# A change to a kernel

A Trainium2 kernel in raw Bass. Each change is traced through the code before it is run; then its result is given, and at the end why.

## The inputs

From the reference program:

~~~python
kernel_name = 'mk_xattn_seq_d4_seqx_r4_0c6d8c'
~~~

The reference program's inputs, by name, type and shape:

~~~text
x: float32 [2, 1024, 256]
ctx_1024: float32 [2, 77, 256]
mask_1xS2_bf0: bool [1, 77]
L0_xattn_norm1_scale: float32 [256]
L0_xattn_norm2_scale: float32 [256]
L0_xattn_Wq: float32 [256, 256]
L0_xattn_bq: float32 [256]
L0_xattn_Wk: float32 [256, 256]
L0_xattn_bk: float32 [256]
L0_xattn_Wv: float32 [256, 256]
L0_xattn_bv: float32 [256]
L0_xattn_Wz: float32 [256, 256]
L0_xattn_bz: float32 [256]
L0_xattn_Wgz: float32 [256, 256]
L0_xattn_bgz: float32 [256]
L0_xattn_Wgh: float32 [256, 256]
L0_xattn_bgh: float32 [256]
L0_xattn_Wg1: float32 [256, 64]
L0_xattn_bg1: float32 [64]
L0_xattn_Wg2: float32 [64, 256]
L0_xattn_bg2: float32 [256]
L0_xattn_Wgc1: float32 [256, 64]
L0_xattn_bgc1: float32 [64]
L0_xattn_Wgc2: float32 [64, 256]
L0_xattn_bgc2: float32 [256]
L0_xattn_Awq: float32 [256, 256]
L0_xattn_abq: float32 [256]
L0_xattn_Awk: float32 [256, 256]
L0_xattn_abk: float32 [256]
L0_xattn_Awv: float32 [256, 256]
L0_xattn_abv: float32 [256]
L0_xattn_Awo: float32 [256, 256]
L0_xattn_abo: float32 [256]
L0_xattn_Wf1: float32 [256, 1024]
L0_xattn_bf1: float32 [1024]
L0_xattn_Wf2: float32 [1024, 256]
L0_xattn_bf2: float32 [256]
L1_xattn_norm1_w: float32 [256]
L1_xattn_norm1_b: float32 [256]
L1_xattn_norm2_w: float32 [256]
L1_xattn_norm2_b: float32 [256]
L1_xattn_norm3_w: float32 [256]
L1_xattn_norm3_b: float32 [256]
L1_xattn_gamma1: float32 [256]
L1_xattn_gamma2: float32 [256]
L1_xattn_fc1_w: float32 [4, 256]
L1_xattn_fc1_b: float32 [4]
L1_xattn_fc2_w: float32 [256, 4]
L1_xattn_fc2_b: float32 [256]
L2_xattn_Wq: float32 [256, 256]
L2_xattn_bq: float32 [256]
L2_xattn_Wk: float32 [256, 256]
L2_xattn_bk: float32 [256]
L2_xattn_Wv: float32 [256, 256]
L2_xattn_bv: float32 [256]
L2_xattn_Wo: float32 [256, 256]
L2_xattn_ln_gamma: float32 [256]
L2_xattn_ln_beta: float32 [256]
L3_xattn_m_norm_w: float32 [256]
L3_xattn_in_proj_w: float32 [256, 1288]
L3_xattn_conv_w: float32 [768, 4]
L3_xattn_conv_b: float32 [768]
L3_xattn_dt_bias: float32 [8]
L3_xattn_A_log: float32 [8]
L3_xattn_D_skip: float32 [8]
L3_xattn_gnorm_w: float32 [512]
L3_xattn_out_proj_w: float32 [512, 256]
L3_xattn_ca_ln_w: float32 [256]
L3_xattn_ca_ln_b: float32 [256]
L3_xattn_Wq: float32 [256, 256]
L3_xattn_Wk: float32 [256, 256]
L3_xattn_Wv: float32 [256, 256]
L3_xattn_Wo: float32 [256, 256]
~~~

## The kernel

This version passes the check below. Parts that the changes do not touch are left out, as marked.

~~~python
from contextlib import ExitStack
import numpy as np
import concourse.bass as bass
from concourse import mybir
F32 = mybir.dt.float32
BF16 = mybir.dt.bfloat16
I32 = mybir.dt.int32
U8 = mybir.dt.uint8
ALU = mybir.AluOpType
ACT = mybir.ActivationFunctionType
AX = mybir.AxisListType
P = 128
B, S, D, M = 2, 1024, 256, 77
DC = D // P
T = 512
J = S // T
SUB = T // P
SLOTS = 8
ROWC = -(-SLOTS * M // P)
HALF = 4 * M
DI, DS, HM, PD = 512, 128, 8, 64
XBC = (DI + 2 * DS) // P
TAPS = 4
SWEEPS_BF, SWEEPS_F = 2, 3
FALLBACK_TEST = ALU.is_lt
TOL = 2.0 ** -20
def layout():
    vec, at = {}, 0
# ... lines 29 to 51 left out
CONST = {"ident": (0, 128), "mean": (128, 256), "last": (256, 384),
         "future": (396, 524), "ones": (524, 652), "eps6": (652, 653), "eps5": (653, 654), "neg": (660, 661), "sel": (661, 665), "half": (665, 667), "head": (667, 675), "row": (675, 678), "same": (678, 806), "copy": (806, 934)}
NCONST = 934
# ... lines 55 to 57 left out
    def put(name, v):
        c[:, CONST[name][0]:CONST[name][1]] = v
# ... lines 60 to 79 left out
def xattn_stack_kernel(nc, xT, ctxT, mask, maskc, vecs, m0, m1, m2, rows6, consts, outT):
    vcol, nvec, mats, sizes = layout()
    with ExitStack() as ctx:
        def sb(name, shape, dt=F32):
            return ctx.enter_context(nc.sbuf_tensor(name, shape, dt))
        sems = {}
        SHARED = (
# ... lines 87 to 103 left out
            (("p1", 16), ("g7_mm0", 8)),
            (("rep_mm", 8), ("g7_mm1", 8)),
            (("mn", 16), ("s70", 8)),
            (("us", 4), ("s71", 8)),
            (("ys", 4), ("yr0", 8)),
            (("p2", 32), ("yr1", 8)),
# ... lines 110 to 114 left out
            (("p2e", 32), ("iev1", 10 * J)),
            (("o6_mm", 4 * B), ("dm_mm0", 8)),
# ... lines 117 to 127 left out
        before, home = {}, {}
# ... lines 129 to 133 left out
        STARTED = {"vector": ("opg", "x1", "x3", "y", "xh")}
# ... lines 135 to 137 left out
        def begin(eng, engine):
            for name in STARTED[engine]:
                eng.sem_inc(sem(name), 1)
        def sem(name):
            name = home.get(name, name)
            if name not in sems:
                sems[name] = ctx.enter_context(nc.semaphore(name))
            return sems[name]
        def after(name, n):
            return sem(name), n + before.get(name, 0)
        X = sb("X", [P, DC, B, S])
        CX = sb("CX", [P, DC, B * M])
        CN = sb("CN", [P, NCONST])
        VC = sb("VC", [P, nvec])
        WA = sb("WA", [P, sizes[0]])
        WB = sb("WB", [P, sizes[2]])
        KB = sb("KB", [P, B * S])
        VB = sb("VB", [P, B * 12 * P])
        KF = sb("KF", [P, 2, 2, B, M])
        VS = sb("VS", [M, 2, B, D])
        CB = sb("CB", [P, 32])
        MX = sb("MX", [P, B, 2, SLOTS])
        IR = sb("IR", [P, B * J, SUB])
        RS = sb("RS", [P, B, 2, SLOTS])
        ARENA = 26640
        AR = sb("AR", [P, ARENA])
        ps = ctx.enter_context(nc.psum_tensor("ps", [P, 8, 512], F32))
        def cn(name, rows=P):
            return CN[0:rows, CONST[name][0]:CONST[name][1]]
        def v(name, k=0):
            return VC[:, vcol[name][0] + k:vcol[name][0] + k + 1]
        def w(name, chunks):
            which, lo, hi = mats[name]
            return (WA, WA, WB)[which][:, lo:hi].rearrange("p (c n) -> p c n", c=chunks)
        class Carver:
            def __init__(self, at=0):
                self.at = at
            def take(self, *shape, parts=P):
                n = int(np.prod(shape))
                a = AR[0:parts, self.at:self.at + n]
                self.at += n
                assert self.at <= ARENA, self.at
                if len(shape) == 1:
                    return a
                names = "abcdef"[:len(shape)]
                pat = "p (" + " ".join(names) + ") -> p " + " ".join(names)
                return a.rearrange(pat, **{k: s for k, s in zip(names[:-1], shape[:-1])})
        c1 = Carver()
        XN = c1.take(DC, B, S)
        H = c1.take(DC, B, J, T + 1)
        lower = c1.at
        Z = c1.take(DC, B, S)
        ZG = c1.take(DC, B, S)
        OPG = c1.take(DC, B, S)
        sweeps_at = c1.at
        UG = [[c1.take(T) for _ in range(DC)] for _ in range(B)]
        GZ = [[c1.take(T) for _ in range(DC)] for _ in range(B)]
        AA = [[c1.take(T) for _ in range(DC)] for _ in range(B)]
        HB = VB[:, 0:DC * B * J * (T + 2) // 2].bitcast(BF16).rearrange(
            "p (c b j s) -> p c b j s", c=DC, b=B, j=J)
        WGB = KB[:, 0:DC * D // 2].bitcast(BF16).rearrange(
            "p (c n) -> p c n", c=DC)
        OKC = sb("OKC", [P, 8])
        TOT = sb("TOT", [1, 4])
        FLAG = sb("FLAG", [1, 4], I32)
        UX = sb("UX", [P, 4, DC, B])
        c1b = Carver(sweeps_at)
        SQ = [c1b.take(DC, T) for _ in range(B)]
        RT = [c1b.take(T) for _ in range(B)]
        GG = [c1b.take(T) for _ in range(B)]
        UNITS = range(B * J)
# ... lines 209 to 211 left out
        GB = [c1c.take(DC, T) for _ in range(B)]
        assert c1c.at <= lower
        c3 = Carver(lower)
        QS = [c3.take(DC, T) for _ in range(B)]
        PX = [c3.take(8 * T + 256) for _ in range(B)]
        PT = [a[:, 0:6 * T].rearrange("p (k t) -> p k t", k=6) for a in PX]
        ST = [c3.take(DC, T) for _ in range(B)]
        PF = [[a[:, 6 * T + k * ROWC * P:6 * T + (k + 1) * ROWC * P] for k in range(2)] for a in PX]
        PTX = [a[0:M, 0:8 * T].rearrange("m (s r t) -> m s r t", s=2, r=4) for a in PX]
        MXP = [VB[:, b * 1024:b * 1024 + T].rearrange("p (s n) -> p s n", s=SUB) for b in range(B)]
        MXT = [VB[:, b * 1024 + T:b * 1024 + 2 * T] for b in range(B)]
        PR = [[PF[b][k][:, 0:SLOTS * M].rearrange("p (h m) -> p h m", h=SLOTS) for k in range(2)] for b in range(B)]
        XC = [c3.take(DC, T) for _ in range(B)]
        RTB = [c3.take(T) for _ in range(B)]
        FH = [[QS[b][:, k, :] if k < 2 else PT[b][:, k - 2, :] for k in range(8)] for b in range(B)]
        KEPT = sb("KEPT", [P, DC * B * M + 2 * D + 2 * P + B * 32])
        NXS = KEPT[:, 0:DC * B * M].rearrange("p (c n) -> p c n", c=DC)
        ECA, ECB = (KEPT[:, DC * B * M + k * D:DC * B * M + (k + 1) * D] for k in range(2))
        G6, GS = (KEPT[:, DC * B * M + 2 * D + k * P:DC * B * M + 2 * D + (k + 1) * P] for k in range(2))
        NF = KEPT[0:M, DC * B * M + 2 * D + 2 * P:].rearrange("m (b n) -> m b n", b=B)
        c4 = Carver(DC * B * S)
        R6 = c4.take(5, D)
        CXC = c4.take(DC, B * M)
        CSQ = c4.take(DC, B * M)
        CRT = c4.take(B * M)
# ... lines 237 to 243 left out
        U5 = c4r.take(T)
        WU = c4r.take(T)
        VR = c4r.take(T)
        U6 = c4r.take(T)
        UTK = c4r.take(SUB, P)
        USR = c4r.take(B, S)
        YSR = c4r.take(B, S)
        MN = c4r.take(B, SUB * J)
        assert c4r.at <= lower
        PE1 = [PX[k // 4][:, (k % 4) * T:(k % 4 + 1) * T] for k in range(8)]
        O6 = [[PX[b][:, (4 + h) * T:(5 + h) * T] for h in range(2)] for b in range(B)]
        RD = [[XC[b][:, h, :] for h in range(2)] for b in range(B)]
        MX4 = VB[:, 0:J * SUB * P].rearrange("p (t n) -> p t n", n=P)
# ... lines 257 to 260 left out
        XBW = XBC * (T + TAPS - 1)
        xb = [c7.take(XBW) for _ in range(B)]
        XB = [a.rearrange("p (c n) -> p c n", c=XBC) for a in xb]
        CV = [c7.take(XBC, T) for _ in range(B)]
        ZF = [c7.take(4, T) for _ in range(B)]
        ef = [c7.take(4 * T) for _ in range(B)]
        EF = [a.rearrange("p (c t) -> p c t", c=4) for a in ef]
        XN3 = [c7.take(DC, T) for _ in range(B)] + [KB[:, k * DC * T:(k + 1) * DC * T].rearrange("p (c t) -> p c t", c=DC) for k in range(B)]
        STATE = [c7.take(DI) for _ in range(B)]
        RN = [c7.take(T) for _ in range(B)]
        BT = [c7.take(P) for _ in range(B)]
        HIST = [c7.take(XBC, TAPS - 1) for _ in range(B)]
        IDB = c7.take(P // 2).bitcast(BF16)
        FUTB = c7.take(P // 2).bitcast(BF16)
# ... lines 275 to 277 left out
        DM = [xb[b][:, 0:1024].rearrange("p (h n) -> p h n", h=HM) for b in range(B)]
        DTX, WX, SE, YT = ([xb[b][:, k:k + 512] for b in range(B)] for k in (1024, 1536, 2048, 2560))
        LAM, ETR, DTR, LR = (ef[0][:, k * T:(k + 1) * T] for k in range(4))
        WR, RR = (ef[1][:, k * T:(k + 1) * T] for k in range(2))
        PARTL = [ef[1][:, 2 * T + k * T // 2:2 * T + (k + 1) * T // 2].bitcast(BF16) for k in range(3)]
        DTM, WM, EEN = (VB[:, k * T:(k + 1) * T].rearrange("p (s n) -> p s n", s=SUB) for k in range(3))
        LP = [VB[:, 3 * T + q * T // 2:3 * T + (q + 1) * T // 2].bitcast(BF16) for q in UNITS]
        D8 = VB[:, 5 * T:6 * T].bitcast(BF16).rearrange("p (h n) -> p h n", h=HM)
        TOT6 = sb("TOT6", [P, 2])
        MKU = sb("MKU", [P, -(-M // 4)], I32)
        MKC = sb("MKC", [P, 1], I32)
        ONE2 = sb("ONE2", [M, 2, 32])
        ONEP = {p: (CN[0:M, CONST["ones"][0]:CONST["ones"][0] + 32],) for p in ("a0", "a3")}
        ONEP["a2"] = (ONE2[:, 0, :], ONE2[:, 1, :])
        KEEP = sb("KEEP", [P, M])
        NEG3 = sb("NEG3", [P, HALF], BF16)
        ONESB = sb("ONESB", [P, P], BF16)
        class Chain:
            PER = 160
            def __init__(self, eng, name):
                self.eng, self.sem, self.base, self.n, self.j = eng, sem(name), 0, 0, 0
            def link(self, ins):
                self.n += 1
                ins.then_inc(self.sem, 1)
                self.eng.wait_ge(self.sem, self.j * self.PER + (self.base + self.n))
            def enter(self, j):
                self.base += self.n
                self.n, self.j = 0, j
            def turn(self):
                assert self.n < self.PER, self.n
                self.eng.sem_inc(self.sem, self.PER - self.n)
            def leave(self, trips):
                self.base += self.PER * trips
                self.n, self.j = 0, 0
        def mm(out, lhsT, rhs, first=True, last=True):
            return nc.tensor.matmul(out, lhsT, rhs, start=first, stop=last)
        def nk(j, per, k):
            return j * per + (k + 1)
        def n2(j, b):
            return nk(j, B, b)
        def tj(j):
            return bass.ds(j * T, T)
        def feat(w_, c, mo):
            return w_[:, c, mo * P:(mo + 1) * P]
        def bc(a, n, axis):
            a = a.unsqueeze(axis)
            shape = list(a.shape)
            shape[axis] = n
            return a.broadcast_to(shape)
        def bank(b, k):
            return ps[:, 4 * b + k, :]
        def bank1(q, k):
            return ps[:, 2 * q + k, :]
        def part_of(q):
            return q % B, slice(q // B * T, (q // B + 1) * T)
        def rows(q):
            return slice(32 * q, 32 * q + 32)
        BS = range(B)
        vidx = {"CQb": 0, "gcb": 2, "zgb": 3, "xob": 5, "q3b": 7, "A": 9, "negm": 10, "xb2": 11}
        def cb(name, k=0):
            return CB[:, vidx[name] + k:vidx[name] + k + 1]
        CQ = w("WqT", 2)
        CG = w("WkT", 2)
        NORMS = {"r1": 0, "r2": B * J, "l1": 2 * B * J, "x3": 3 * B * J, "r3": 4 * B * J, "l3": 5 * B * J}
        CENTRED = {"l1": 0, "x3": B * J, "l3": 2 * B * J}
        RT_OF = {"r1": RTR1, "r2": RTB, "l1": RT1, "x3": RTB, "r3": RT7, "l3": RTB}
        LAYER = {"a0": 0, "a2": 1, "a3": 2}
        SETS = {"a0": 0, "a2": 2 * B * J, "a3": 6 * B * J}
        CHUNKS = {"a0": 0, "a2": 4 * J, "a3": 8 * J}
        KEYS = {"a0": 0, "a2": 2, "a3": 6}
        PARTS = {"a0": 1, "a2": 2, "a3": 1}
        def norm_pe(pe, p, j, sq, mean, units=BS, at=bank, meanwhile=None):
            if mean:
                for b in units:
                    pe.wait_ge(*after("norm_sum", CENTRED[p] + n2(j, b)))
                    mm(at(b, 0), cn("mean"), sq[b][:, 0, :]).then_inc(sem("norm_mean"), 1)
            if meanwhile:
                meanwhile(0)
                meanwhile(1)
            for b in units:
                pe.wait_ge(*after("norm_sqs", NORMS[p] + n2(j, b)))
                mm(at(b, 1), cn("mean"), sq[b][:, 0, :]).then_inc(sem("norm_ms"), 1)
        def norm_act(act, p, j, src, sq, eps, mean, xc=None, units=BS, at=bank):
            for b in units:
                if mean:
                    act.wait_ge(*after("norm_xc", CENTRED[p] + n2(j, b)))
                nc.scalar.activation(sq[b][:, :, :], xc[b] if mean else src(b), ACT.Square).then_inc(sem("norm_sq"), 1)
            nc.scalar.preload_act_table_set("natural_log_exp_and_others")
            for b in units:
                rt = RT_OF[p][b]
                act.wait_ge(*after("norm_ms", NORMS[p] + n2(j, b)))
                nc.scalar.activation(rt, at(b, 1), ACT.Ln, bias=cn(eps)).then_inc(sem("norm_ln"), 1)
                act.wait_ge(*after("norm_ln", NORMS[p] + n2(j, b)))
                nc.scalar.activation(rt, rt, ACT.Exp, scale=-0.5).then_inc(sem("norm_rt"), 1)
# ... lines 372 to 384 left out
        K_BANK, V_BANK = {"a0": 2, "a2": 6, "a3": 0}, {"a0": 6, "a2": 5, "a3": 2}
        def keys_pe(pe, p, wk):
            for g in range(2):
                for c in range(DC):
                    last = mm(ps[:, K_BANK[p] + g, 0:B * M], feat(wk, c, g), CX[:, c, :], c == 0, c == DC - 1)
                last.then_inc(sem("kv_kp"), 1)
        def values_pe(pe, p, wv):
            for b in BS:
                for c in range(DC):
                    last = mm(ps[0:M, V_BANK[p], b * D:(b + 1) * D], CX[:, c, b * M:(b + 1) * M], wv[:, c, :], c == 0, c == DC - 1)
            last.then_inc(sem("kv_vp"), 1)
        def prep_act(act, p):
            act.wait_ge(*after("kv_vp", LAYER[p] + 1))
            if PARTS[p] == 1:
                nc.scalar.activation(VS[:, 0, :, :].rearrange("m b n -> m (b n)"), ps[0:M, V_BANK[p], :], ACT.Copy).then_inc(sem("kv_vs"), 1)
                return
            act.wait_ge(*after("vz", 1))
            for k in range(2):
                half = slice(16 * k, 16 * k + 16)
                ins = nc.scalar.activation(VS[:, k, :, :].rearrange("m b (h n) -> m (b h) n", n=32)[:, :, half],
                                           ps[0:M, V_BANK[p], :].rearrange("m (h n) -> m h n", n=32)[:, :, half], ACT.Copy)
            ins.then_inc(sem("kv_vs"), 1)
        def prep_dve(dve, p, bias):
            for g in range(2):
                keys = ps[:, K_BANK[p] + g, 0:B * M]
                dve.wait_ge(*after("kv_kp", 2 * LAYER[p] + g + 1))
                if p == "a3":
                    nc.vector.scalar_tensor_tensor(out=KF[:, 0, g, :, :], in0=keys.rearrange("p (b m) -> p b m", b=B), scalar=32 ** -0.5,
                                                   in1=bc(KEEP[:, :], B, 1), op0=ALU.mult, op1=ALU.mult).then_inc(sem("kv_kb"), 1)
                for k in range(PARTS[p]) if p != "a3" else ():
                    nc.vector.tensor_scalar(KF[:, k, g, :, :].rearrange("p b m -> p (b m)"), keys, v(bias, g),
                                            32 ** -0.5 if PARTS[p] == 1 else cn("half")[:, k:k + 1], ALU.add, ALU.mult).then_inc(sem("kv_kb"), 1)
        def key_sets(p):
            return [(g, k) for g in range(DC) for k in range(PARTS[p])]
        def nset(p, j, i, b):
            return SETS[p] + nk(j, DC * PARTS[p] * B, i * B + b)
        def nchunk(p, j, g, b):
            return CHUNKS[p] + nk(j, DC * B, g * B + b)
        def nunit(p, j, b):
            return LAYER[p] * B * J + n2(j, b)
# ... lines 425 to 442 left out
                    last = nc.tensor.transpose(bank(b, 0)[:, s * P:(s + 1) * P], MXP[b][:, s, :], cn("ident"))
# ... lines 444 to 496 left out
        def lin_pe(pe, sig, j, wname_or_ap, rhs, order, ready=None, batches=BS):
            for b in batches:
                if ready is not None:
                    ready(b)
                for mo in range(DC):
                    for c in range(DC):
                        last = mm(bank(b, order[mo]), feat(wname_or_ap, c, mo), rhs(b, c), c == 0, c == DC - 1)
                    last.then_inc(sem(sig), 1)
# ... lines 505 to 521 left out
        def of(name, b):
            return name + "01"[b]
        block = ctx.enter_context(nc.Block())
        def xs(b, j):
            return X[:, :, b, tj(j)]
# ... lines 527 to 551 left out
        def _(pool):
            nc.gpsimd.dma_start(X[:, :, :, :].rearrange("p c b s -> p (c b s)"), xT).then_inc(sem("ld_x"), 16)
            pool.wait_ge(*after("ld_ffn", 16))
            pool.wait_ge(*after("h", 8 * (SWEEPS_BF + SWEEPS_F + 2)))
            for c in range(DC):
                nc.gpsimd.tensor_scalar(w("Wf1", 2)[:, c, :], w("Wf1", 2)[:, c, :], v("n2", c), None, ALU.mult).then_inc(sem("wf1"), 1)
            nc.gpsimd.memset(VB[:, 0:B * 1024], 0.0).then_inc(sem("mz"), 1)
            pool.wait_ge(*after("x1", B * J))
            nc.gpsimd.memset(MX4.rearrange("p t n -> p (t n)"), 0.0).then_inc(sem("mz"), 1)
            nc.gpsimd.memset(VS[:, :, :, :].rearrange("m k b n -> m (k b n)"), 0.0).then_inc(sem("vz"), 1)
            nc.gpsimd.memset(ONE2[:, :, :].rearrange("m k n -> m (k n)"), 0.0).then_inc(sem("oz"), 1)
            pool.wait_ge(*after("oz", 1))
            for k in range(2):
                nc.gpsimd.memset(ONE2[:, k, 16 * k:16 * k + 16], 1.0).then_inc(sem("oz"), 1)
            for q in UNITS:
                pool.wait_ge(*after("b1_ri", q + 1))
                pr = PR[q % B][q // B][:, 0:4, 0:M]
                nc.gpsimd.tensor_tensor(pr, pr, bc(RS[:, q % B, q // B, 0:4], M, 2), ALU.mult).then_inc(sem("b1_pn"), 1)
            pool.wait_ge(*after("um", B))
            nc.gpsimd.memset(VB[:, 0:B * 1024], 0.0).then_inc(sem("mz"), 1)
            pool.wait_ge(*after("x3", 4 * J))
            for b in BS:
                nc.gpsimd.memset(STATE[b], 0.0).then_inc(sem("m0"), 1)
            h3 = lambda a: a.rearrange("p (h n) -> p h n", h=HM)
            for piece, b, j, s in mamba_order():
                if piece == "s1":
                    q = B * j + b
                    pool.wait_ge(*after(of("dtx", b), 4 * j + s + 1))
                    nc.gpsimd.tensor_tensor(h3(WX[b]), h3(DTX[b]), bc(WM[:, s, 32 * q:32 * q + HM], PD, 2), ALU.mult).then_inc(sem(of("wx", b)), 1)
            for b in BS:
                pool.wait_ge(*after(of("x4", b), J))
            nc.gpsimd.memset(VB[:, 0:B * 1024], 0.0).then_inc(sem("mz"), 1)
        @block.tensor
        def _(pe):
# ... lines 586 to 593 left out
                last = nc.tensor.transpose(ps[:, 6, c * P:(c + 1) * P], F6C[:, c * P:(c + 1) * P], cn("ident"))
# ... lines 595 to 597 left out
                last = nc.tensor.transpose(ps[:, 7, c * P:(c + 1) * P], E6[:, c * P:(c + 1) * P], cn("ident"))
# ... lines 599 to 660 left out
            def sweep(j, hin, wgt):
                for q in range(2 * B):
                    jj, b = q // B, q % B
                    pe.wait_ge(*after("h", nk(j, 8, 2 * q + 1)))
                    for mo in range(DC):
                        for c in range(DC):
                            last = mm(bank(b, 2 * jj + mo), wgt[:, c, mo * P:(mo + 1) * P], hin[:, c, b, jj, 0:T], c == 0, False)
                        last = mm(bank(b, 2 * jj + mo), cn("ident"), ZG[:, mo, b, jj * T:(jj + 1) * T], False, True)
                        last.then_inc(sem("hm"), 1)
# ... lines 670 to 680 left out
            def queries(j):
                lin_pe(pe, "q0_mm", j, CQ, lambda b, c: XN[:, c, b, tj(j)], (0, 1))
# ... lines 683 to 746 left out
                    last = nc.tensor.transpose(bank1(q, 1)[0:M, s * P:(s + 1) * P], PR[q % B][q // B][:, s, 0:M], cn("ident"))
# ... lines 748 to 768 left out
                last = nc.tensor.transpose(ps[:, 1, s * P:(s + 1) * P], U6[:, s * P:(s + 1) * P], cn("ident"))
# ... lines 770 to 772 left out
            for q in UNITS:
                mm(ps[:, q, :], cn("copy")[rows(q)], U6[rows(q)]).then_inc(sem("rep_mm"), 1)
            pe.wait_ge(*after("kv_kb", KEYS["a2"] + 4))
            pe.wait_ge(*after("kv_vs", LAYER["a2"] + 1))
            pe.wait_ge(*after("v_ln", 1))
            for q in UNITS:
                mm(ps[:, 4 + q, :], GS[rows(q)], U6[rows(q)]).then_inc(sem("rep_mm"), 1)
            pe.wait_ge(*after("us", B * J))
            pe.wait_ge(*after("ys", B * J))
            def maxima(b, t):
                if t >= 2:
                    pe.wait_ge(*after("mn", 8 * b + t - 1))
                for half in range(2):
                    g = (2 * t + half) % 4
                    last = mm(bank(b, 2 * (t % 2) + half), USR[rows(g), b, t * P:(t + 1) * P], YSR[rows(g), b, half * T:(half + 1) * T])
                last.then_inc(sem("p1"), 1)
            def turned(b):
                pe.wait_ge(*after("mx4", b + 1))
                for t in range(SUB * J):
                    last = nc.tensor.transpose(bank(b, t // 4)[:, (t % 4) * P:(t % 4 + 1) * P], MX4[:, t, :], cn("ident"))
                last.then_inc(sem("mr_mm"), 1)
            def weights(b, half, k):
                n = 16 * b + 8 * half + k
                if k >= 3 or half:
                    pe.wait_ge(*after("p2e", n - 2))
                g = k % 4
                mm(bank(b, n % 3), YSR[rows(g), b, k * P:(k + 1) * P], USR[rows(g), b, half * T:(half + 1) * T]).then_inc(sem("p2"), 1)
            def values(b, half, i):
                n = 2 * b + half
                pe.wait_ge(*after("p2e", 16 * b + 8 * half + 4 * i + 4))
                if i == 0 and half:
                    pe.wait_ge(*after("o6c", n))
                for g in range(4):
                    k = 4 * i + g
                    last = mm(bank(b, 3)[rows(g)], UTK[:, g, 32 * (B * i + b):32 * (B * i + b) + 32], PE1[k], i == 0, i == 1)
                last.then_inc(sem("o6_mm"), 1)
            def dens(b):
                for half in range(2):
                    pe.wait_ge(*after("o6c", 2 * b + half + 1))
                    mm(bank(b, half), cn("row")[:, 1:2].broadcast_to([P, P]), O6[b][half]).then_inc(sem("den_mm"), 1)
            def tail(b):
                for half in range(2):
                    q = B * half + b
                    for mo in range(DC):
                        pe.wait_ge(*after("d_ln", 2 * b + half + 1))
                        to = bank(b, 2 + mo if half == 0 else mo)
                        mm(to, ECA[rows(q), mo * P:(mo + 1) * P], U5[rows(q)], True, False)
                        if mo == 0:
                            pe.wait_ge(*after("oo", 2 * b + half + 1))
                        mm(to, ECB[:, mo * P:(mo + 1) * P], O6[b][half], False, True).then_inc(sem("x2_mm"), 1)
            for t in range(SUB * J):
                maxima(0, t)
            for t in range(2):
                maxima(1, t)
            turned(0)
            pe.wait_ge(*after("um", 1))
            for half in range(2):
                for k in range(SUB * J):
                    weights(0, half, k)
                    if half == 0 and k < 6:
                        maxima(1, k + 2)
                    if k >= 5 and k % 4 == 1:
                        values(0, half, 0)
                values(0, half, 1)
                if half == 0:
                    turned(1)
            pe.wait_ge(*after("um", 2))
            for half in range(2):
                for k in range(SUB * J):
                    weights(1, half, k)
                    if k == 5:
                        values(1, half, 0)
                    if k == 3:
                        tail(0) if half else dens(0)
                values(1, half, 1)
            dens(1)
            tail(1)
            pe.wait_ge(*after("x2", 4 * B))
            def queries2(j, batches):
                lin_pe(pe, "q2_mm", j, w("Wq2", 2), lambda b, c: X[:, c, b, tj(j)], (2, 3), None, batches)
            def half_of_layer2(j, meanwhile=None):
                pe.wait_ge(*after("x3", j * 4))
                attn_pe(pe, "a2", j)
                for b in BS:
                    pe.wait_ge(*after("att_ctx", nchunk("a2", j, 1, b)))
                    for mo in range(DC):
                        for c in range(DC):
                            last = mm(bank(b, mo), feat(w("Wo2", 2), c, mo), ST[b][:, c, :], c == 0, c == DC - 1)
                        last.then_inc(sem("o2_mm"), 1)
                for b in BS:
                    pe.wait_ge(*after("o2", nk(j, 4, 2 * b + 1)))
                norm_pe(pe, "x3", j, ST, True, meanwhile=meanwhile)
# ... lines 865 to 903 left out
                    pe.wait_ge(sem("rows"), 1)
                    for k in range(SUB):
                        last = nc.tensor.transpose(ps[:, 4, k * P:(k + 1) * P], DTR[:, k * P:(k + 1) * P], cn("ident"))
                    for k in range(SUB):
                        last = nc.tensor.transpose(ps[:, 6, k * P:(k + 1) * P], LR[:, k * P:(k + 1) * P], cn("ident"))
# ... lines 909 to 911 left out
                        last = nc.tensor.transpose(ps[:, 5, k * P:(k + 1) * P], WR[:, k * P:(k + 1) * P], cn("ident"))
                    last.then_inc(sem("rows_mm"), 1)
                    pe.wait_ge(sem("ltm"), 1)
                    mm(ps[:, 7, :], cn("last"), RN[0]).then_inc(sem("een_mm"), 1)
# ... lines 916 to 936 left out
                        last = nc.tensor.transpose(bank(b, 0)[:, c * P:(c + 1) * P], CV[b][:, c, sub], cn("ident"))
                    last.then_inc(sem(of("xt_mm", b)), 1)
                    nc.tensor.transpose(bank(b, 1)[:, 0:P], CV[b][:, 4, sub], cn("ident"))
# ... lines 940 to 990 left out
        def _(act):
# ... lines 992 to 1025 left out
            def gates(j):
                for q in range(2 * B):
                    jj, b = q // B, q % B
                    for mo in range(DC):
                        act.wait_ge(*after("hm", nk(j, 8, 2 * q + mo)))
                        act.wait_ge(*after("h", nk(j, 8, 4 + 2 * q + mo)))
                        nc.scalar.activation(UG[b][mo], bank(b, 2 * jj + mo), ACT.Sigmoid).then_inc(sem("g"), 1)
# ... lines 1033 to 1083 left out
            for q in UNITS:
                act.wait_ge(*after("b1_tr", q + 1))
                nc.scalar.activation(PT1[q], bank1(q, 1)[0:M, :], ACT.Copy).then_inc(sem("b1_pt"), 1)
            act.wait_ge(*after("h4_mm", 1))
            nc.scalar.activation(U5, ps[:, 0, :], ACT.Gelu, bias=v("fc1b")).then_inc(sem("h4"), 1)
            nc.scalar.preload_act_table_set("natural_log_exp_and_others")
            nc.scalar.activation(cb("A"), v("alog"), ACT.Exp).then_inc(sem("expa"), 1)
            prep_act(act, "a2")
            act.wait_ge(*after("var_mm", 1))
            nc.scalar.activation(VR, ps[:, 4, :], ACT.Ln, bias=cn("eps5")).then_inc(sem("v_ln"), 1)
            act.wait_ge(*after("v_ln", 1))
            nc.scalar.activation(VR, VR, ACT.Exp, scale=-0.5).then_inc(sem("v_r"), 1)
            act.wait_ge(*after("ut_mm", 1))
            nc.scalar.activation(UTK.rearrange("p s n -> p (s n)"), ps[:, 1, :], ACT.Copy).then_inc(sem("ut"), 1)
            for q in UNITS:
                b, span = part_of(q)
                act.wait_ge(*after("rep_mm", q + 1))
                nc.scalar.activation(USR[:, b, span], ps[:, q, :], ACT.Copy).then_inc(sem("us"), 1)
            def weights(b, half):
                for k in range(SUB * J):
                    n = 16 * b + 8 * half + k
                    act.wait_ge(*after("p2", n + 1))
                    if n >= 8 and k % 4 == 0:
                        act.wait_ge(*after("o6_mm", (n - 8) // 4 + 1))
                    nc.scalar.activation(PE1[k], bank(b, n % 3), ACT.Exp).then_inc(sem("p2e"), 1)
            def dens(b):
                for half in range(2):
                    act.wait_ge(*after("den_mm", 2 * b + half + 1))
                    nc.scalar.activation(RD[b][half], bank(b, half), ACT.Ln).then_inc(sem("d_ln"), 1)
                for half in range(2):
                    act.wait_ge(*after("d_ln", 2 * b + half + 1))
                    nc.scalar.activation(RD[b][half], RD[b][half], ACT.Exp, scale=-1.0).then_inc(sem("d_r"), 1)
            for half in range(2):
                weights(0, half)
            weights(1, 0)
            dens(0)
            weights(1, 1)
            dens(1)
            with act.Fori(0, J) as j:
                for b in BS:
                    for mo in range(DC):
                        act.wait_ge(*after("q2_mm", nk(j, 4, 2 * b + mo)))
                        nc.scalar.activation(QS[b][:, mo, :], bank(b, 2 + mo), ACT.Identity, bias=v("bq2", mo)).then_inc(sem("att_q"), 1)
                attn_act(act, "a2", j)
                norm_act(act, "x3", j, None, ST, "eps5", True, XC)
# ... lines 1129 to 1131 left out
            act.wait_ge(sem("dt1"), 1)
            nc.scalar.activation(ETR, ETR, ACT.Exp, scale=-1.0).then_inc(sem("et"), 1)
            act.wait_ge(sem("et"), 1)
            nc.scalar.activation(ETR, ETR, ACT.Ln, bias=cn("ones")[:, 0:1]).then_inc(sem("l1p"), 1)
            act.wait_ge(sem("led"), 1)
            nc.scalar.activation(WR, WR, ACT.Exp).then_inc(sem("ew"), 1)
            for piece, b, j, s in mamba_order():
                n = 4 * j + s
# ... lines 1140 to 1191 left out
        def _(dve):
            begin(dve, "vector")
            ch = Chain(dve, "dve_step")
            TT, TS, STT = nc.vector.tensor_tensor, nc.vector.tensor_scalar, nc.vector.scalar_tensor_tensor
# ... lines 1196 to 1361 left out
            TS(U5, U5, cn("row")[:, 0:1], None, ALU.add).then_inc(sem("u5"), 1)
# ... lines 1363 to 1384 left out
            ET_A = cb("A")
# ... lines 1386 to 1388 left out
            ch.link(TT(U6, U5, VR, ALU.mult))
            TS(U6, U6, cn("row")[:, 1:2], None, ALU.add).then_inc(sem("u6"), 1)
            for q in UNITS:
                b, span = part_of(q)
                dve.wait_ge(*after("rep_mm", B * J + q + 1))
                TS(YSR[:, b, span], ps[:, 4 + q, :], cn("row")[:, 2:3], None, ALU.add).then_inc(sem("ys"), 1)
            for c in range(4):
                TS(w("Wout", 4)[:, c, :], w("Wout", 4)[:, c, :], v("gnw", c), None, ALU.mult)
            def maxima(b, t):
                dve.wait_ge(*after("p1", 8 * b + t + 1))
                nc.vector.tensor_reduce(MN[:, b, t:t + 1], ps[:, 4 * b + 2 * (t % 2):4 * b + 2 * (t % 2) + 2, :].rearrange("p k n -> p (k n)"), AX.X, ALU.max,
                                        negate=True).then_inc(sem("mn"), 1)
            def turned(b):
                dve.wait_ge(*after("mn", 8 * b + 8))
                if b == 0:
                    dve.wait_ge(*after("mz", 2))
                else:
                    dve.wait_ge(*after("mr_mm", 1))
                nc.vector.tensor_copy(MX4.rearrange("p t (g n) -> p t g n", g=4)[:, :, :, 6], bc(MN[:, b, :], 4, 2)).then_inc(sem("mx4"), 1)
                dve.wait_ge(*after("mr_mm", b + 1))
                TT(USR[:, b, :], USR[:, b, :], ps[:, 4 * b:4 * b + 2, :].rearrange("p k n -> p (k n)"), ALU.add).then_inc(sem("um"), 1)
            def kept(b, half):
                dve.wait_ge(*after("o6_mm", 4 * b + 2 * half + 2))
                nc.vector.tensor_copy(O6[b][half], bank(b, 3)).then_inc(sem("o6c"), 1)
            def tail(b):
                for half in range(2):
                    dve.wait_ge(*after("d_r", 2 * b + half + 1))
                    dve.wait_ge(*after("o6c", 2 * b + half + 1))
                    TT(O6[b][half], O6[b][half], RD[b][half], ALU.mult).then_inc(sem("oo"), 1)
                for half in range(2):
                    for mo in range(DC):
                        xd = X[:, mo, b, half * T:(half + 1) * T]
                        dve.wait_ge(*after("x2_mm", 4 * b + 2 * half + mo + 1))
                        TT(xd, bank(b, 2 + mo if half == 0 else mo), xd, ALU.add).then_inc(sem("x2"), 1)
            for t in range(SUB * J):
                maxima(0, t)
            for t in range(2):
                maxima(1, t)
            turned(0)
            for t in range(2, SUB * J):
                maxima(1, t)
            kept(0, 0)
            turned(1)
            kept(0, 1)
            tail(0)
            for half in range(2):
                kept(1, half)
            tail(1)
            dve.wait_ge(*after("x2", 4 * B))
            dve.wait_ge(*after("mz", 3))
            with dve.Fori(0, J) as j:
                ch.enter(j)
                attn_dve(dve, "a2", j)
                for b in BS:
                    for mo in range(DC):
                        xd = X[:, mo, b, tj(j)]
                        dve.wait_ge(*after("o2_mm", nk(j, 4, 2 * b + mo)))
                        STT(out=xd, in0=bank(b, mo), scalar=cb("xb2", mo), in1=xd, op0=ALU.add, op1=ALU.add).then_inc(sem("o2"), 1)
                dve.wait_ge(*after("o2", nk(j, 4, 3)))
                norm_dve(dve, "x3", j, lambda b: xs(b, j), RTB, lambda b: XC[b], True, XC, ST)
                for b in BS:
                    dve.wait_ge(*after("norm_xn", NORMS["x3"] + n2(j, b)))
                    for c in range(DC):
                        TS(X[:, c, b, tj(j)], XC[b][:, c, :], v("lg2", c), v("lb2", c), ALU.mult, ALU.add).then_inc(sem("x3"), 1)
                ch.turn()
            ch.leave(J)
# ... lines 1455 to 1470 left out
            ins.then_inc(sem("rows"), 1)
            dve.wait_ge(sem("rows"), 1)
# ... lines 1473 to 1553 left out
def pack_cols(a, n):
    out = np.zeros((n * P,), np.float32)
    a = np.asarray(a).reshape(-1)
    out[:a.size] = a
    return out.reshape(n, P).T
def kernel(**inputs):
# ... lines 1560 to 1565 left out
    def chunks(a):
        k, n = a.shape
        return a.reshape(k // P, P, n).transpose(1, 0, 2).reshape(P, -1)
    vecs = np.zeros((P, nvec), f)
    def put(name, a, n):
        vecs[:, vcol[name][0]:vcol[name][1]] = pack_cols(a, n)
# ... lines 1572 to 1592 left out
    def putm(name, a):
        which, lo, hi = mats[name]
        packs[which][:, lo:hi] = a
# ... lines 1596 to 1625 left out
    args = [nc.dram_tensor(f"in_{k}", a.shape, mybir.dt.from_np(a.dtype), kind="ExternalInput").ap() for k, a in arrays.items()]
    out = nc.dram_tensor("out", (P, DC, B, S), F32, kind="ExternalOutput").ap()
# ... lines 1628 to 1632 left out
~~~

## The check

Each version is built for the chip and then run in the instruction-level simulator with its race detector on. The run must end, and the outputs must be finite and agree with the reference within bounds. A version can fail by a data race, a semaphore race, a deadlock, NaN or inf, wrong values, a read of memory that it has not written, or a refusal by the build. The simulator fills memory that was never written with NaN and refuses most reads of bytes that still belong to an earlier tile.

## Change 1, to the kernel above

~~~diff
--- before.py
+++ after.py
@@ -101,19 +101,19 @@
             (("xr", B * J), ("dm1", 8)),
             (("wf1", 2), ("wx0", 8)),
             (("ad", 16), ("iev0", 10 * J)),
-            (("p1", 16), ("g7_mm0", 8)),
+            (("p1", 8), ("g7_mm0", 8)),
             (("rep_mm", 8), ("g7_mm1", 8)),
-            (("mn", 16), ("s70", 8)),
-            (("us", 4), ("s71", 8)),
+            (("mn", 8), ("s70", 8)),
+            (("us", 4), ("xev", 2), ("s71", 8)),
             (("ys", 4), ("yr0", 8)),
-            (("p2", 32), ("yr1", 8)),
+            (("p2", 12), ("yr1", 8)),
             (("mx4", B), ("y70", 8)),
             (("mr_mm", B), ("y71", 8)),
             (("o6c", 2 * B), ("cv0", 6 * J)),
             (("oo", 2 * B), ("cv1", 6 * J)),
             (("um", B), ("wx1", 8)),
-            (("p2e", 32), ("iev1", 10 * J)),
-            (("o6_mm", 4 * B), ("dm_mm0", 8)),
+            (("p2e", 12), ("iev1", 10 * J)),
+            (("o6_mm", 4 * B), ("e_mm", 2), ("dm_mm0", 8)),
             (("den_mm", 2 * B), ("dm_mm1", 8)),
             (("b1_ri", B * J), ("x40", J)),
             (("b1_pn", B * J), ("x41", J)),
@@ -250,9 +250,12 @@
         YSR = c4r.take(B, S)
         MN = c4r.take(B, SUB * J)
         assert c4r.at <= lower
-        PE1 = [PX[k // 4][:, (k % 4) * T:(k % 4 + 1) * T] for k in range(8)]
-        O6 = [[PX[b][:, (4 + h) * T:(5 + h) * T] for h in range(2)] for b in range(B)]
-        RD = [[XC[b][:, h, :] for h in range(2)] for b in range(B)]
+        PE1 = [PX[n][:, 0:8 * T] for n in range(2)]
+        XE = [PX[1][:, mo * 4 * T:(mo + 1) * 4 * T] for mo in range(DC)]
+        O6 = [QS[n // 2][:, n % 2, :] for n in range(2 * B)]
+        RD = [XC[n // 2][:, n % 2, :] for n in range(2 * B)]
+        FREE = (0, 1, 2, 4, 5, 6, 0, 1)
+        GROUPS = ((0, 3), (3, 6), (6, 8))
         MX4 = VB[:, 0:J * SUB * P].rearrange("p (t n) -> p t n", n=P)
         XC1, SQ1 = XC + QS, ST + [PT[b][:, 0:2] for b in range(B)]
         RT1 = RTB + [PT[b][:, 2] for b in range(B)]
@@ -567,6 +570,10 @@
                 pool.wait_ge(*after("b1_ri", q + 1))
                 pr = PR[q % B][q // B][:, 0:4, 0:M]
                 nc.gpsimd.tensor_tensor(pr, pr, bc(RS[:, q % B, q // B, 0:4], M, 2), ALU.mult).then_inc(sem("b1_pn"), 1)
+            for mo in range(DC):
+                pool.wait_ge(*after("xev", mo + 1))
+                xd = X[:, mo, :, :].rearrange("p b (h t) -> p h b t", h=J)
+                nc.gpsimd.tensor_tensor(xd, xd, XE[mo].rearrange("p (h b t) -> p h b t", h=J, b=B), ALU.add).then_inc(sem("xe"), 1)
             pool.wait_ge(*after("um", B))
             nc.gpsimd.memset(VB[:, 0:B * 1024], 0.0).then_inc(sem("mz"), 1)
             pool.wait_ge(*after("x3", 4 * J))
@@ -779,74 +786,88 @@
                 mm(ps[:, 4 + q, :], GS[rows(q)], U6[rows(q)]).then_inc(sem("rep_mm"), 1)
             pe.wait_ge(*after("us", B * J))
             pe.wait_ge(*after("ys", B * J))
-            def maxima(b, t):
-                if t >= 2:
-                    pe.wait_ge(*after("mn", 8 * b + t - 1))
-                for half in range(2):
-                    g = (2 * t + half) % 4
-                    last = mm(bank(b, 2 * (t % 2) + half), USR[rows(g), b, t * P:(t + 1) * P], YSR[rows(g), b, half * T:(half + 1) * T])
+            def half_set(n):
+                return 4 * (n % 2)
+            def linear(mo, to):
+                for q in UNITS:
+                    last = mm(ps[:, to + q, :], ECA[rows(q), mo * P:(mo + 1) * P], U5[rows(q)])
+                last.then_inc(sem("e_mm"), 1)
+            def maxima(b, i, to):
+                for g in range(4):
+                    t, half = 2 * i + g // 2, g % 2
+                    last = mm(ps[:, to + g, :], USR[rows(g), b, t * P:(t + 1) * P], YSR[rows(g), b, half * T:(half + 1) * T])
                 last.then_inc(sem("p1"), 1)
-            def turned(b):
+            def turned(b, to):
                 pe.wait_ge(*after("mx4", b + 1))
                 for t in range(SUB * J):
-                    last = nc.tensor.transpose(bank(b, t // 4)[:, (t % 4) * P:(t % 4 + 1) * P], MX4[:, t, :], cn("ident"))
+                    last = nc.tensor.transpose(ps[:, to + t // 4, (t % 4) * P:(t % 4 + 1) * P], MX4[:, t, :], cn("ident"))
                 last.then_inc(sem("mr_mm"), 1)
-            def weights(b, half, k):
-                n = 16 * b + 8 * half + k
-                if k >= 3 or half:
-                    pe.wait_ge(*after("p2e", n - 2))
-                g = k % 4
-                mm(bank(b, n % 3), YSR[rows(g), b, k * P:(k + 1) * P], USR[rows(g), b, half * T:(half + 1) * T]).then_inc(sem("p2"), 1)
-            def values(b, half, i):
-                n = 2 * b + half
-                pe.wait_ge(*after("p2e", 16 * b + 8 * half + 4 * i + 4))
-                if i == 0 and half:
-                    pe.wait_ge(*after("o6c", n))
+            linear(0, 0)
+            maxima(0, 0, 4)
+            pe.wait_ge(*after("xev", 1))
+            maxima(0, 1, 0)
+            pe.wait_ge(*after("mn", 1))
+            maxima(0, 2, 4)
+            pe.wait_ge(*after("mn", 2))
+            maxima(0, 3, 0)
+            pe.wait_ge(*after("mn", 3))
+            maxima(1, 0, 4)
+            turned(0, 0)
+            pe.wait_ge(*after("mn", 5))
+            linear(1, 4)
+            pe.wait_ge(*after("um", 1))
+            maxima(1, 1, 0)
+            pe.wait_ge(*after("xev", 2))
+            maxima(1, 2, 4)
+            pe.wait_ge(*after("mn", 6))
+            maxima(1, 3, 0)
+            turned(1, 4)
+            def weights(n, m):
+                b, half = n // 2, n % 2
+                first, past = GROUPS[m]
+                order = 3 * n + m
+                if order == 0:
+                    pe.wait_ge(*after("mn", 8))
+                elif order == 1:
+                    pe.wait_ge(*after("um", 2))
+                else:
+                    pe.wait_ge(*after("p2e", order - 1))
+                for k in range(first, past):
+                    g = k % 4
+                    last = mm(ps[:, half_set(order) + k - first, :], YSR[rows(g), b, k * P:(k + 1) * P], USR[rows(g), b, half * T:(half + 1) * T])
+                last.then_inc(sem("p2"), 1)
+            def values(n, i):
+                b = n // 2
+                pe.wait_ge(*after("p2e", 3 * n + 2 + i))
+                if n >= 2 and i == 0:
+                    pe.wait_ge(*after("d_ln", n - 1))
                 for g in range(4):
                     k = 4 * i + g
-                    last = mm(bank(b, 3)[rows(g)], UTK[:, g, 32 * (B * i + b):32 * (B * i + b) + 32], PE1[k], i == 0, i == 1)
+                    last = mm(ps[rows(g), half_set(n) + 3, :], UTK[:, g, 32 * (B * i + b):32 * (B * i + b) + 32], PE1[n % 2][:, k * T:(k + 1) * T], i == 0, i == 1)
                 last.then_inc(sem("o6_mm"), 1)
-            def dens(b):
-                for half in range(2):
-                    pe.wait_ge(*after("o6c", 2 * b + half + 1))
-                    mm(bank(b, half), cn("row")[:, 1:2].broadcast_to([P, P]), O6[b][half]).then_inc(sem("den_mm"), 1)
-            def tail(b):
-                for half in range(2):
-                    q = B * half + b
-                    for mo in range(DC):
-                        pe.wait_ge(*after("d_ln", 2 * b + half + 1))
-                        to = bank(b, 2 + mo if half == 0 else mo)
-                        mm(to, ECA[rows(q), mo * P:(mo + 1) * P], U5[rows(q)], True, False)
-                        if mo == 0:
-                            pe.wait_ge(*after("oo", 2 * b + half + 1))
-                        mm(to, ECB[:, mo * P:(mo + 1) * P], O6[b][half], False, True).then_inc(sem("x2_mm"), 1)
-            for t in range(SUB * J):
-                maxima(0, t)
-            for t in range(2):
-                maxima(1, t)
-            turned(0)
-            pe.wait_ge(*after("um", 1))
-            for half in range(2):
-                for k in range(SUB * J):
-                    weights(0, half, k)
-                    if half == 0 and k < 6:
-                        maxima(1, k + 2)
-                    if k >= 5 and k % 4 == 1:
-                        values(0, half, 0)
-                values(0, half, 1)
-                if half == 0:
-                    turned(1)
-            pe.wait_ge(*after("um", 2))
-            for half in range(2):
-                for k in range(SUB * J):
-                    weights(1, half, k)
-                    if k == 5:
-                        values(1, half, 0)
-                    if k == 3:
-                        tail(0) if half else dens(0)
-                values(1, half, 1)
-            dens(1)
-            tail(1)
+            def den(n):
+                pe.wait_ge(*after("o6c", n + 1))
+                mm(ps[:, half_set(n) + 3, :], cn("row")[:, 1:2].broadcast_to([P, P]), O6[n]).then_inc(sem("den_mm"), 1)
+            for n in range(2 * B):
+                weights(n, 0)
+                if n:
+                    values(n - 1, 1)
+                weights(n, 1)
+                if n:
+                    den(n - 1)
+                weights(n, 2)
+                values(n, 0)
+            values(3, 1)
+            def output(n):
+                pe.wait_ge(*after("oo", n + 1))
+                for mo in range(DC):
+                    if n == 3:
+                        pe.wait_ge(*after("x2", mo + 1))
+                    mm(ps[:, FREE[2 * n + mo], :], ECB[:, mo * P:(mo + 1) * P], O6[n]).then_inc(sem("x2_mm"), 1)
+            output(0)
+            den(3)
+            for n in range(1, 2 * B):
+                output(n)
             pe.wait_ge(*after("x2", 4 * B))
             def queries2(j, batches):
                 lin_pe(pe, "q2_mm", j, w("Wq2", 2), lambda b, c: X[:, c, b, tj(j)], (2, 3), None, batches)
@@ -1099,26 +1120,30 @@
                 b, span = part_of(q)
                 act.wait_ge(*after("rep_mm", q + 1))
                 nc.scalar.activation(USR[:, b, span], ps[:, q, :], ACT.Copy).then_inc(sem("us"), 1)
-            def weights(b, half):
-                for k in range(SUB * J):
-                    n = 16 * b + 8 * half + k
-                    act.wait_ge(*after("p2", n + 1))
-                    if n >= 8 and k % 4 == 0:
-                        act.wait_ge(*after("o6_mm", (n - 8) // 4 + 1))
-                    nc.scalar.activation(PE1[k], bank(b, n % 3), ACT.Exp).then_inc(sem("p2e"), 1)
-            def dens(b):
-                for half in range(2):
-                    act.wait_ge(*after("den_mm", 2 * b + half + 1))
-                    nc.scalar.activation(RD[b][half], bank(b, half), ACT.Ln).then_inc(sem("d_ln"), 1)
-                for half in range(2):
-                    act.wait_ge(*after("d_ln", 2 * b + half + 1))
-                    nc.scalar.activation(RD[b][half], RD[b][half], ACT.Exp, scale=-1.0).then_inc(sem("d_r"), 1)
-            for half in range(2):
-                weights(0, half)
-            weights(1, 0)
-            dens(0)
-            weights(1, 1)
-            dens(1)
+            for mo in range(DC):
+                act.wait_ge(*after("e_mm", mo + 1))
+                nc.scalar.activation(XE[mo], ps[:, 4 * mo:4 * mo + 4, :].rearrange("p q n -> p (q n)"), ACT.Copy).then_inc(sem("xev"), 1)
+            def weights(n, m):
+                first, past = GROUPS[m]
+                to = 4 * ((3 * n + m) % 2)
+                act.wait_ge(*after("p2", 3 * n + m + 1))
+                nc.scalar.activation(PE1[n % 2][:, first * T:past * T], ps[:, to:to + past - first, :].rearrange("p k n -> p (k n)"), ACT.Exp).then_inc(sem("p2e"), 1)
+            def den(n):
+                act.wait_ge(*after("den_mm", n + 1))
+                nc.scalar.activation(RD[n], ps[:, 4 * (n % 2) + 3, :], ACT.Ln).then_inc(sem("d_ln"), 1)
+                act.wait_ge(*after("d_ln", n + 1))
+                nc.scalar.activation(RD[n], RD[n], ACT.Exp, scale=-1.0).then_inc(sem("d_r"), 1)
+            for n in range(2 * B):
+                if n == 1:
+                    act.wait_ge(*after("xe", 2))
+                elif n:
+                    act.wait_ge(*after("o6_mm", 2 * n - 2))
+                weights(n, 0)
+                weights(n, 1)
+                if n:
+                    den(n - 1)
+                weights(n, 2)
+            den(3)
             with act.Fori(0, J) as j:
                 for b in BS:
                     for mo in range(DC):
@@ -1394,46 +1419,51 @@
                 TS(YSR[:, b, span], ps[:, 4 + q, :], cn("row")[:, 2:3], None, ALU.add).then_inc(sem("ys"), 1)
             for c in range(4):
                 TS(w("Wout", 4)[:, c, :], w("Wout", 4)[:, c, :], v("gnw", c), None, ALU.mult)
-            def maxima(b, t):
-                dve.wait_ge(*after("p1", 8 * b + t + 1))
-                nc.vector.tensor_reduce(MN[:, b, t:t + 1], ps[:, 4 * b + 2 * (t % 2):4 * b + 2 * (t % 2) + 2, :].rearrange("p k n -> p (k n)"), AX.X, ALU.max,
+            def maxima(b, i, at):
+                dve.wait_ge(*after("p1", 4 * b + i + 1))
+                nc.vector.tensor_reduce(MN[:, b, 2 * i:2 * i + 2], ps[:, at:at + 4, :].rearrange("p (t k) n -> p t (k n)", t=2), AX.X, ALU.max,
                                         negate=True).then_inc(sem("mn"), 1)
             def turned(b):
-                dve.wait_ge(*after("mn", 8 * b + 8))
+                dve.wait_ge(*after("mn", 4 * b + 4))
                 if b == 0:
                     dve.wait_ge(*after("mz", 2))
                 else:
                     dve.wait_ge(*after("mr_mm", 1))
                 nc.vector.tensor_copy(MX4.rearrange("p t (g n) -> p t g n", g=4)[:, :, :, 6], bc(MN[:, b, :], 4, 2)).then_inc(sem("mx4"), 1)
+            def lowered(b, at):
                 dve.wait_ge(*after("mr_mm", b + 1))
-                TT(USR[:, b, :], USR[:, b, :], ps[:, 4 * b:4 * b + 2, :].rearrange("p k n -> p (k n)"), ALU.add).then_inc(sem("um"), 1)
-            def kept(b, half):
-                dve.wait_ge(*after("o6_mm", 4 * b + 2 * half + 2))
-                nc.vector.tensor_copy(O6[b][half], bank(b, 3)).then_inc(sem("o6c"), 1)
-            def tail(b):
-                for half in range(2):
-                    dve.wait_ge(*after("d_r", 2 * b + half + 1))
-                    dve.wait_ge(*after("o6c", 2 * b + half + 1))
-                    TT(O6[b][half], O6[b][half], RD[b][half], ALU.mult).then_inc(sem("oo"), 1)
-                for half in range(2):
-                    for mo in range(DC):
-                        xd = X[:, mo, b, half * T:(half + 1) * T]
-                        dve.wait_ge(*after("x2_mm", 4 * b + 2 * half + mo + 1))
-                        TT(xd, bank(b, 2 + mo if half == 0 else mo), xd, ALU.add).then_inc(sem("x2"), 1)
-            for t in range(SUB * J):
-                maxima(0, t)
-            for t in range(2):
-                maxima(1, t)
+                TT(USR[:, b, :], USR[:, b, :], ps[:, at:at + 2, :].rearrange("p k n -> p (k n)"), ALU.add).then_inc(sem("um"), 1)
+            for i in range(4):
+                maxima(0, i, 4 * (i % 2 == 0))
             turned(0)
-            for t in range(2, SUB * J):
-                maxima(1, t)
-            kept(0, 0)
+            maxima(1, 0, 4)
+            lowered(0, 0)
+            for i in range(1, 4):
+                maxima(1, i, 4 * (i % 2 == 0))
             turned(1)
-            kept(0, 1)
-            tail(0)
-            for half in range(2):
-                kept(1, half)
-            tail(1)
+            lowered(1, 4)
+            def kept(n):
+                dve.wait_ge(*after("o6_mm", 2 * n + 2))
+                nc.vector.tensor_copy(O6[n], ps[:, 4 * (n % 2) + 3, :]).then_inc(sem("o6c"), 1)
+            def scaled(n):
+                dve.wait_ge(*after("d_r", n + 1))
+                dve.wait_ge(*after("o6c", n + 1))
+                TT(O6[n], O6[n], RD[n], ALU.mult).then_inc(sem("oo"), 1)
+            def added(n):
+                b, half = n // 2, n % 2
+                for mo in range(DC):
+                    xd = X[:, mo, b, half * T:(half + 1) * T]
+                    dve.wait_ge(*after("x2_mm", 2 * n + mo + 1))
+                    TT(xd, ps[:, FREE[2 * n + mo], :], xd, ALU.add).then_inc(sem("x2"), 1)
+            kept(0)
+            for n in range(1, 2 * B):
+                scaled(n - 1)
+                kept(n)
+            dve.wait_ge(*after("xe", 2))
+            added(0)
+            scaled(3)
+            for n in range(1, 2 * B):
+                added(n)
             dve.wait_ge(*after("x2", 4 * B))
             dve.wait_ge(*after("mz", 3))
             with dve.Fori(0, J) as j:
~~~

### Trace

1. The hunks, in order.
 - SHARED: `p1` and `mn` 16→8, `p2` and `p2e` 32→12. `("xev", 2)` goes between `us` and `s71`, and `("e_mm", 2)` between `o6_mm` and `dm_mm0`.
 - Buffers: PE1 becomes two 8*T rows in PX[0] and PX[1]. XE overlays PX[1], O6 goes to QS, and RD stays in XC. FREE and GROUPS are new.
 - Pool: two adds of XE into X, semaphore `xe`.
 - PE: `linear`, four-bank `maxima`, grouped `weights`, and new `values`, `den`, `output`.
 - ACT: two `xev` copies, wide Exp, `den` per n.
 - DVE: two-tile `maxima`, `lowered`, `kept`, `scaled`, `added`.

2. Counts. `p1`: 2 batches × 4 calls = 8. `mn`: 8. `p2` and `p2e`: 4 n × 3 groups = 12. `o6_mm`: 4 n × 2 = 8 = 4*B. `e_mm`: 2, `xev`: 2. Each matches its SHARED number.

3. Does each shared semaphore run its names in tuple order? `after` returns `sem(name), n + before.get(name, 0)`, and `sem` maps through `home`. The loop that fills `before` and `home` is left out (lines 129 to 133). The printed pairs fix its meaning. `("p1", …), ("g7_mm0", 8)` and `("us", 4), ("ys", 4)` with their later partners put an earlier user first with its total, and `n + before` offsets a later user by the totals ahead of it. So `before["xev"]` = 4 and `before["o6_mm"]` = 0, while `before["e_mm"]` = 4*B = 8.

4. `xev` first. ACT raises `us` to 4, and only then `xev` to 5 and 6. PE's `xev` waits are for 5 and 6, and PE has passed `us` >= 4 before `linear(0, 0)`. Tuple order and program order agree.

5. `e_mm` next. PE program order from `ys` on is `linear(0, 0)`, `maxima(0, 0, 4)`, wait `xev` 1, …, `linear(1, 4)`, and much later `values`, which increments `o6_mm`. Therefore both `e_mm` increments come before all eight `o6_mm` increments, the reverse of the tuple.
 The first `linear` raises the shared semaphore from 0 to 1. ACT runs `act.wait_ge(*after("e_mm", mo + 1))` with mo = 0, so it waits for 1 + 8 = 9.

6. Can anything else bring that semaphore to 9 while ACT waits? Its other users are `o6_mm` and `dm_mm0`. `dm_mm0` is the later Mamba layer's, past the PE line `pe.wait_ge(*after("x2", 4 * B))`. `o6_mm` comes from `values(n, i)`, which begins by waiting for `p2e` 3n+2+i. `p2e` comes from ACT's Exp, placed after both `xev` copies in the same stream. So ACT stays at `e_mm`.
 PE issues `maxima(0, 0, 4)` (`p1` = 1) and then stops at `pe.wait_ge(*after("xev", 1))`. Only ACT's copy behind the stuck wait increments `xev`, and `s71` belongs to a later layer. DVE does `maxima(0, 0, 4)`, raising `mn` to 1, and then waits for `p1` 2, which PE never issues. Pool waits for `xev` 1. Every one of these four engines is now waiting on another, with the semaphore at 1 of 9.

7. Might a race be met instead? Were execution to continue, an `o6_mm` wait of 2 could be met too early by the two `e_mm` increments: `kept(0)` waits for `o6_mm` 2 at base 0, and could then read bank 3 before `values` has written it. That place lies behind `p1` 2 in DVE's stream and is never reached. The stall precedes it.

8. The remaining places, as if the offset were right. PSUM sets:
 - `linear(0, 0)` fills banks 0-3, freed by `us` 4. `maxima(0, 0, 4)` fills 4-7, freed by `ys` 4.
 - `maxima(0, 1, 0)` follows `xev` 1, `maxima(0, 2, 4)` follows `mn` 1, `maxima(0, 3, 0)` follows `mn` 2, and `maxima(1, 0, 4)` follows `mn` 3.
 - `turned(0, 0)` follows `mx4` 1, which DVE issues after `mn` 4. `linear(1, 4)` follows `mn` 5, the read of `maxima(1, 0, 4)`.
 - `maxima(1, 1, 0)` follows `um` 1, and `turned(1, 4)` follows `mx4` 2, after `mn` 8.
 DVE's `4 * (i % 2 == 0)` gives 4, 0, 4, 0 for b = 0, and for b = 1 with i = 1, 2, 3 gives 0, 4, 0. Both agree with PE.

9. Weights sets. `order` 0 uses banks 0-2 after `mn` 8, `order` 1 uses 4-6 after `um` 2, and `order` 2 uses 0-1 after `p2e` 1. At order 11 (n = 3, m = 2) the wait is `p2e` 10, the previous user of set 4. No group reaches bank 3 or 7, since groups hold at most three banks. `values(n)` uses 3 or 7; for n = 2 it waits for `d_ln` 1, the read of `den(0)` in bank 3. These close.

10. XE against PE1. XE[0] and XE[1] cover all of PX[1][:, 0:8*T], which is PE1[1]. Before ACT's `weights(1, 0)` it waits for `xe` 2, so Pool has finished reading. PE1[0] at n = 2 waits for `o6_mm` 2, both `values(0)`, and PE1[1] at n = 3 waits for `o6_mm` 4.

11. Operands. Pool's add takes X and XE, both SBUF, so the Trainium skill's rule that GpSimd cannot touch PSUM is kept. X viewed as `p h b t` has steps 512, 1024 and 1, and XE's bank index q = 2h + b matches it. DVE's `added` waits for `xe` 2 before touching X. The output banks reused at n = 3 (FREE 0, 1) wait for `x2` 1 and 2. ECA's writer is in left-out lines; nothing rests on it here.

12. Weighing. Data, banks and shapes trace cleanly. The forecast rests on step 5: an offset of 8 placed before increments that program order puts first. It holds on every schedule, because ACT needs 9 and at most 1 can arrive. The left-out loop that fills `before` is the one reservation, and the use in `after` leaves little room for another reading. The expected failure is a deadlock at ACT's first `e_mm` wait, with PE at `xev`, DVE at `p1` and Pool at `xev`.

Verdict before the run: it deadlocks (chance of passing: 4 in 100).

### Result

The version deadlocked.

~~~text
DeadlockException: Deadlock detected!
simulate(): machine quiescent with 60 timeline(s) still parked — deadlock:
  core 0 I-1264: parked on SemWait { wait: SyncWait { sync_type: semaphore, id: 123, ant_name: Some("us_xev_s71"), wait_mode: sem_ge_imm, wait_value: Some(5), wait_reg: None }, receive_overhead_ns: 29 }
  core 0 I-131: parked on SemWait { wait: SyncWait { sync_type: semaphore, id: 123, ant_name: Some("us_xev_s71"), wait_mode: sem_ge_imm, wait_value: Some(5), wait_reg: None }, receive_overhead_ns: 35 }
[cut]
~~~

## Trying a fix

Step 5 found it: SHARED lists `o6_mm` before `e_mm`, but PE increments `e_mm` first. The message's `us_xev_s71` waits for 5 are `xev` 1 after `us` 4; the cut part shows no `e_mm` wait. A repair can put `e_mm` first in the tuple.

~~~diff
--- before.py
+++ after.py
@@ -114,5 +114,5 @@
             (("um", B), ("wx1", 8)),
             (("p2e", 12), ("iev1", 10 * J)),
-            (("o6_mm", 4 * B), ("e_mm", 2), ("dm_mm0", 8)),
+            (("e_mm", 2), ("o6_mm", 4 * B), ("dm_mm0", 8)),
             (("den_mm", 2 * B), ("dm_mm1", 8)),
             (("b1_ri", B * J), ("x40", J)),
~~~

ACT then waits for 1 and 2, which the two `linear` calls supply. The `o6_mm` waits start from base 2, and `dm_mm0` still starts from 10. Every `o6_mm` increment needs `p2e`, which ACT gives only after both `e_mm` waits, so none can meet those waits early. The new risk is a fault that the early stall hid in the grouped weights, the reuse of QS and PX, or the output banks; the printed waits close each of these. Chance of passing: 88 in 100.

The patched version passed the check.

The run confirms that with `e_mm` first the program ends with right values in the simulator; the patched version was not run on a chip. The patch cures the fault: it changes two offsets, adds no wait and gives up no overlap and no part of the change. No other place needs mending. The try's "the cut part shows no `e_mm` wait" cannot be known; it is the two printed lines that show none.

## Why change 1 failed

The rule is that names sharing a semaphore through `n + before.get(name, 0)` must be listed in the order in which their increments happen. It comes from the kernel's own `after`; the loop filling `before` is left out, and both the message and the passing swap fit this reading. Before the change the tuple held only `o6_mm` and `dm_mm0`, in program order.

A chip would hang too (not run): its semaphore waits are just as unsatisfiable, which the Trainium skill's hang page names as a cause of hangs.

The trace in hindsight. The forecast was right, and steps 5 and 6 decided it; both hold. Step 3 rested on the left-out loop that fills `before`; the message supports that reading for `xev`, and the passing swap supports it for `e_mm`. Step 7's premature `o6_mm` wait was never reached, and in the patched version `o6_mm` has offset 2, so it is absent there. The closings of steps 8 to 11 agree with the passing run, for the simulator only; ECA's writer in step 11 stays on left-out lines.

To carry over. When a change adds a name to a semaphore shared through cumulative offsets, or moves the increments of one, check that the tuple lists the names in the order in which their increments happen in the program, and compute the first wait of each name.
